# A change to a kernel

A Trainium2 kernel in Tile. Each change is traced through the code before it is run; then its result is given, and at the end why.

## The inputs

The reference program's inputs, by name, type and shape:

~~~text
L0_attn_x: float32 [16, 256, 128]
L0_attn_W_theta: float32 [32, 128]
L0_attn_W_phi: float32 [32, 128]
L0_attn_W_g: float32 [128, 128]
L0_ffn_w1_w: float32 [512, 128]
L0_ffn_w1_s: float32 [512]
L0_ffn_w2_w: float32 [512, 128]
L0_ffn_w2_s: float32 [512]
L0_ffn_h1_w: float32 [512, 512]
L0_ffn_h1_s: float32 [512]
L0_ffn_h2_w: float32 [512, 512]
L0_ffn_h2_s: float32 [512]
L0_ffn_w3_w: float32 [128, 512]
L0_ffn_w3_s: float32 [128]
L1_attn_W_Q: float32 [128, 128]
L1_attn_W_K: float32 [128, 128]
L1_attn_W_V: float32 [128, 128]
L1_attn_W_O: float32 [128, 128]
L1_ffn_Wr: float32 [8, 128]
L1_ffn_A: float32 [8, 64, 128]
L1_ffn_Bw: float32 [8, 128, 64]
~~~

## The kernel

This version passes the check below.

~~~python
import math
from collections import Counter
from contextlib import ExitStack
import numpy as np
import concourse.bass as bass
import concourse.tile as tile
from concourse import mybir
from concourse.masks import make_causal_mask, make_identity
from concourse._compat import with_exitstack
F32 = mybir.dt.float32
U32 = mybir.dt.uint32
AF = mybir.ActivationFunctionType
ALU = mybir.AluOpType
AX = mybir.AxisListType
PSUM = bass.MemoryType.PSUM
P = 128
B, S, D = 16, 256, 128
NT = B * S // P
GT = 4
TG = GT * P
PATIENCE = 3.0
BATCHES = [2] * 6 + [1] * 4
FIRST = [sum(BATCHES[:g]) for g in range(len(BATCHES))]
NG = len(BATCHES)
HID = 512
KC = HID // P
LAT = 32
NH, DK = 16, 8
NE, RANK = 8, 64
EPS = 1e-5
NEG = -1e30
@with_exitstack
def macaron_kernel(ctx: ExitStack, tc: tile.TileContext, a: dict, out: bass.AP):
    nc = tc.nc
    cst = ctx.enter_context(tc.tile_pool(name="cst", bufs=1))
    lnp = ctx.enter_context(tc.tile_pool(name="lnp", bufs=2))
    act = ctx.enter_context(tc.tile_pool(name="act", bufs=2))
    att = ctx.enter_context(tc.tile_pool(name="att", bufs=2))
    prb = ctx.enter_context(tc.tile_pool(name="prb", bufs=3))
    sml = ctx.enter_context(tc.tile_pool(name="sml", bufs=3))
    ps_s = ctx.enter_context(tc.tile_pool(name="ps_s", bufs=1, space=PSUM))
    ps_f = ctx.enter_context(tc.tile_pool(name="ps_f", bufs=2, space=PSUM))
    ps_m = ctx.enter_context(tc.tile_pool(name="ps_m", bufs=1, space=PSUM))
    ps_o = ctx.enter_context(tc.tile_pool(name="ps_o", bufs=1, space=PSUM))
    x = cst.tile([P, NT, D], F32, name="x")
    xd = a["x"].rearrange("(n p) d -> p n d", p=P)
    def load_x(g):
        ts = slice(2 * FIRST[g], 2 * (FIRST[g] + BATCHES[g]))
        nc.sync.dma_start(x[:, ts, :], xd[:, ts, :])
    def load(name, shape, src, queue):
        t = cst.tile(shape, F32, name=name)
        queue.dma_start(t, src)
        return t
    load_x(0)
    w1T = load("w1T", [P, HID], a["w1T"], nc.scalar)
    w2T = load("w2T", [P, HID], a["w2T"], nc.scalar)
    s1 = load("s1", [P, KC], a["s1"], nc.gpsimd)
    s2 = load("s2", [P, KC], a["s2"], nc.gpsimd)
    g1s = load("g1s", [P, KC], a["g1s"], nc.gpsimd)
    g2s = load("g2s", [P, KC], a["g2s"], nc.gpsimd)
    h1T = load("h1T", [P, KC, HID], a["h1T"].rearrange("(k p) o -> p k o", p=P), nc.sync)
    load_x(1)
    h2T = load("h2T", [P, KC, HID], a["h2T"].rearrange("(k p) o -> p k o", p=P), nc.sync)
    w3s = load("w3s", [P, KC, D], a["w3T"].rearrange("(k p) o -> p k o", p=P), nc.sync)
    s3 = load("s3", [P, D], a["s3"].partition_broadcast(P), nc.sync)
    wth = load("wth", [LAT, D], a["wth"], nc.sync)
    wph = load("wph", [LAT, D], a["wph"], nc.sync)
    wgT = load("wgT", [P, D], a["wgT"], nc.sync)
    wrT = load("wrT", [P, NE], a["wrT"], nc.sync)
    ea = load("ea", [P, KC, D], a["ea"].rearrange("(c p) h -> p c h", p=P), nc.sync)
    ebT = load("ebT", [P, KC, D], a["ebT"].rearrange("(c p) h -> p c h", p=P), nc.sync)
    eid = load("eid", [P, KC], a["eid"], nc.sync)
    for g in range(2, NG):
        load_x(g)
    wqk = load("wqk", [P, 2, D], a["wqk"].rearrange("d (n k) -> d n k", n=2), nc.sync)
    wvT = load("wvT", [P, D], a["wvT"], nc.sync)
    wo = load("wo", [P, 2, D], a["wo"].rearrange("(h p) d -> p h d", p=P), nc.sync)
    cosT = load("cosT", [P, S], a["cosT"], nc.sync)
    sinT = load("sinT", [P, S], a["sinT"], nc.sync)
    qmask = load("qmask", [P, 2], a["qmask"], nc.sync)
    kmask = load("kmask", [P, 4], a["kmask"], nc.sync)
    kone = load("kone", [P, 4], a["kone"], nc.sync)
    mrow = load("mrow", [P, 2], a["mrow"], nc.sync)
    ident = cst.tile([P, P], F32, name="ident")
    make_identity(nc, ident)
    hident = cst.tile([P, P], F32, name="hident")
    nc.gpsimd.tensor_scalar(hident, ident, 0.5, None, ALU.mult)
    causal = cst.tile([P, P], F32, name="causal")
    make_causal_mask(nc, causal, NEG)
    vms, mxs = [], []
    for i in range(2):
        vm = cst.tile([P, GT, 4, 4, 32], F32, name=f"vm{i}")
        nc.gpsimd.memset(vm, 0.0)
        for j in range(4):
            o = 8 + 16 * (j % 2)
            nc.gpsimd.memset(vm.rearrange("p t r j c -> p (t r) j c")[:, :, j, o : o + DK], 1.0)
        vms.append(vm)
        mx = cst.tile([P, 2, P], F32, name=f"mx{i}")
        nc.gpsimd.memset(mx, 0.0)
        mxs.append(mx)
    mhalf = cst.tile([P, GT], F32, name="mhalf")
    nc.gpsimd.memset(mhalf, -0.5)
    pht = cst.tile([P, D], F32, name="pht")
    def fold_w3():
        for k in range(KC):
            nc.vector.scalar_tensor_tensor(w3s[:, k, :], w3s[:, k, :], 0.5, s3, ALU.mult, ALU.mult)
    def fold_rest():
        nc.gpsimd.tensor_scalar(ebT, ebT, 0.5, None, ALU.mult)
        pn = ps_m.tile([P, D], F32, name="pm")
        nc.tensor.matmul(pn, wph, wth, start=True, stop=True)
        nc.vector.tensor_scalar(pht, pn, 1.0 / math.sqrt(D), None, ALU.mult)
    def step(*chain, bank=None, until=None, take=(), free=(), after=None, exps=False):
        return dict(chain=chain, bank=bank, until=until, take=take, free=free, after=after, exps=exps, done=0.0)
    def normed(g):
        n, t0 = 2 * BATCHES[g], 2 * FIRST[g]
        yield step(("DVE", 0.44 * n), ("POOL", 1.3), ("DVE", 0.4 * n), take=("xn",))
        st = sml.tile([P, GT, 6], F32, name="st")
        mv = sml.tile([P, GT, 2], F32, name="mv")
        for t in range(n):
            nc.vector.bn_stats(st[:, t, :], x[:, t0 + t, :])
        for t in range(n):
            nc.vector.bn_aggr(mv[:, t, :], st[:, t, :])
        ve = sml.tile([P, GT], F32, name="ve")
        nc.gpsimd.tensor_scalar(ve[:, :n], mv[:, :n, 1], EPS, None, ALU.add)
        rstd = sml.tile([P, GT], F32, name="rstd")
        nc.gpsimd.tensor_tensor(rstd[:, :n], ve[:, :n], mhalf[:, :n], ALU.pow)
        xn = lnp.tile([P, GT, D], F32, name="xn", bufs=3)
        for t in range(n):
            nc.vector.tensor_scalar(
                xn[:, t, :], x[:, t0 + t, :], mv[:, t, 0:1], rstd[:, t : t + 1], ALU.subtract, ALU.mult
            )
        return xn
    def by_feature(g, xn, keep=False):
        n = 2 * BATCHES[g]
        yield step(
            ("PE", 0.15 * n), ("DVE", 0.17 * n), bank="m", until="DVE", take=("xnT",), free=() if keep else ("xn",)
        )
        pt = ps_m.tile([P, GT, P], F32, name="pm")
        for t in range(n):
            nc.tensor.transpose(pt[:, t, :], xn[:, t, :], ident)
        xnT = lnp.tile([P, TG], F32, name="xnT", bufs=6)
        nc.vector.tensor_copy(xnT[:, : n * P], pt[:, :n, :].rearrange("p t n -> p (t n)"))
        return xnT
    def add_residual(g, po):
        xs = x[:, 2 * FIRST[g] : 2 * (FIRST[g] + BATCHES[g]), :]
        nc.vector.tensor_tensor(xs, xs, po, ALU.add)
    xnTs = {}
    def ahead(g):
        xn = yield from normed(g)
        xnTs[g] = yield from by_feature(g, xn)
    def ffn(g):
        n = 2 * BATCHES[g]
        N = n * P
        yield step(("PE", 0.43 * n), ("ACT", 0.7), ("DVE", 0.8))
        xnT = xnTs.pop(g)
        h = act.tile([P, KC, TG], F32, name="h")
        for c in range(KC):
            if c > 0:
                yield step(
                    ("PE", 0.43 * n), ("ACT", 0.7), ("DVE", 0.8),
                    free=("xnT",) if c == KC - 1 else (),
                )
            pu = ps_f.tile([P, TG], F32, name="pf")
            nc.tensor.matmul(pu[:, :N], w1T[:, c * P : (c + 1) * P], xnT[:, :N], start=True, stop=True)
            pw = ps_f.tile([P, TG], F32, name="pf")
            nc.tensor.matmul(pw[:, :N], w2T[:, c * P : (c + 1) * P], xnT[:, :N], start=True, stop=True)
            sil = act.tile([P, TG], F32, name="sil")
            nc.scalar.activation(sil[:, :N], pu[:, :N], AF.Silu, scale=s1[:, c : c + 1])
            nc.vector.scalar_tensor_tensor(
                h[:, c, :N], pw[:, :N], s2[:, c : c + 1], sil[:, :N], ALU.mult, ALU.mult
            )
        for w, s in ((h1T, g1s), (h2T, g2s)):
            nh = act.tile([P, KC, TG], F32, name="h")
            for c in range(KC):
                yield step(("PE", 0.43 * n))
                ph = ps_f.tile([P, TG], F32, name="pf")
                for k in range(KC):
                    if k == KC // 2:
                        yield step(("PE", 0.43 * n), ("ACT", 0.7))
                    nc.tensor.matmul(
                        ph[:, :N], w[:, k, c * P : (c + 1) * P], h[:, k, :N],
                        start=(k == 0), stop=(k == KC - 1),
                    )
                nc.scalar.activation(nh[:, c, :N], ph[:, :N], AF.Gelu, scale=s[:, c : c + 1])
            h = nh
        for t in range(n):
            yield step(("PE", 1.8), *([("DVE", 0.7)] if t == n - 1 else []), exps=True)
            if t == 0:
                po = ps_f.tile([P, TG], F32, name="pf")
            for k in range(KC):
                nc.tensor.matmul(
                    po[:, t * P : (t + 1) * P], h[:, k, t * P : (t + 1) * P], w3s[:, k, :],
                    start=(k == 0), stop=(k == KC - 1),
                )
        add_residual(g, po[:, :N].rearrange("p (t d) -> p t d", d=D))
    def nonlocal_attn(g):
        nb = BATCHES[g]
        xn = yield from normed(g)
        xnT = yield from by_feature(g, xn, keep=True)
        def product(lhs, rhs, name):
            pp = ps_m.tile([P, 2, D], F32, name="pm")
            for b in range(nb):
                if lhs is None:
                    for t in range(2):
                        v = xn[:, 2 * b + t, :]
                        nc.tensor.matmul(pp[:, b, :], v, v, start=(t == 0), stop=(t == 1))
                else:
                    nc.tensor.matmul(pp[:, b, :], lhs[:, b, :], rhs, start=True, stop=True)
            m = act.tile([P, 2, D], F32, name=name)
            nc.vector.tensor_copy(m[:, :nb], pp[:, :nb])
            return m
        yield step(("PE", 0.45 * nb), ("DVE", 0.2 * nb), bank="m", until="DVE", free=("xn",))
        gram = product(None, None, "gram")
        yield step(("PE", 0.22 * nb), ("DVE", 0.2 * nb), bank="m", until="DVE")
        m = product(gram, pht, "gph")
        yield step(("PE", 0.22 * nb), ("DVE", 0.2 * nb), bank="m", until="DVE")
        m = product(m, wgT, "eff")
        yield step(("PE", 0.45 * nb), ("DVE", 0.35 * nb), bank="m", until="DVE", free=("xnT",))
        po = ps_m.tile([P, GT, D], F32, name="pm")
        for t in range(2 * nb):
            nc.tensor.matmul(po[:, t, :], xnT[:, t * P : (t + 1) * P], m[:, t // 2, :], start=True, stop=True)
        add_residual(g, po[:, : 2 * nb, :])
    def first_tokens(nb, xnT):
        cls = act.tile([P, 2, P], F32, name="cls")
        nc.gpsimd.tensor_copy(
            cls[:, :nb], xnT.rearrange("p (b s) -> p b s", b=2)[:, :nb, 0:1].to_broadcast([P, nb, P])
        )
        return cls
    def gates(nb, cls):
        pl = ps_m.tile([P, nb, NE], F32, name="pm")
        for b in range(nb):
            nc.tensor.matmul(pl[:, b, :], cls[:, b, :], wrT, start=True, stop=True)
        lg = sml.tile([P, nb, NE], F32, name="lg")
        nc.vector.tensor_copy(lg, pl)
        mx = sml.tile([P, nb, 8], F32, name="mx")
        ix = sml.tile([P, nb, 8], U32, name="ix")
        for b in range(nb):
            nc.vector.max(mx[:, b, :], lg[:, b, :])
            nc.vector.max_index(ix[:, b, :], mx[:, b, :], lg[:, b, :])
        ixf = sml.tile([P, nb, 2], F32, name="ixf")
        nc.vector.tensor_copy(ixf, ix[:, :, 0:2])
        wt = sml.tile([P, nb, 2], F32, name="wt")
        nc.vector.tensor_tensor(wt, mx[:, :, 0:2], mx[:, :, 0:1].to_broadcast([P, nb, 2]), ALU.subtract)
        ew = sml.tile([P, nb, 2], F32, name="ew")
        nc.scalar.activation(ew, wt, AF.Exp)
        sm = sml.tile([P, nb], F32, name="sm")
        nc.vector.tensor_reduce(sm, ew, AX.X, ALU.add)
        rs = sml.tile([P, nb], F32, name="rs")
        nc.vector.reciprocal(rs, sm)
        gw = sml.tile([P, nb, 2], F32, name="gw")
        nc.vector.tensor_tensor(gw, ew, rs.unsqueeze(2).to_broadcast([P, nb, 2]), ALU.mult)
        eq = sml.tile([P, nb, 2, KC], F32, name="eq")
        flat = [P, nb * 2, KC]
        nc.vector.tensor_tensor(
            eq.rearrange("p b j c -> p (b j) c"), eid.unsqueeze(1).to_broadcast(flat),
            ixf.rearrange("p b j -> p (b j)").unsqueeze(2).to_broadcast(flat), ALU.is_equal,
        )
        ge = sml.tile([P, nb, 2, KC], F32, name="ge")
        nc.vector.tensor_tensor(
            ge.rearrange("p b j c -> p (b j) c"), eq.rearrange("p b j c -> p (b j) c"),
            gw.rearrange("p b j -> p (b j)").unsqueeze(2).to_broadcast(flat), ALU.mult,
        )
        gs = sml.tile([P, nb, KC], F32, name="gs")
        nc.vector.tensor_tensor(gs, ge[:, :, 0, :], ge[:, :, 1, :], ALU.add)
        return gs
    def experts(g):
        nb = BATCHES[g]
        xn = yield from normed(g)
        xnT = yield from by_feature(g, xn)
        yield step(("POOL", 0.5), take=("gb",))
        cls = first_tokens(nb, xnT)
        yield step(
            ("PE", 0.3 * nb), ("DVE", 2.5), ("ACT", 0.3), ("DVE", 1.2), ("POOL", 1.1 * nb), bank="m", until="PE"
        )
        gs = gates(nb, cls)
        gb = act.tile([P, KC, 2, D], F32, name="gb")
        for b in range(nb):
            nc.gpsimd.tensor_tensor(
                gb[:, :, b, :], ebT, gs[:, b, :].unsqueeze(2).to_broadcast([P, KC, D]), ALU.mult
            )
        yield step(("PE", 0.9 * nb), ("DVE", 0.25 * nb), bank="m", until="DVE", free=("gb",), take=("we",))
        pw = ps_m.tile([P, 2, D], F32, name="pm")
        for c in range(KC):
            nc.tensor.matmul(pw[:, :nb], ea[:, c, :], gb[:, c, :nb], start=(c == 0), stop=(c == KC - 1))
        we = act.tile([P, 2, D], F32, name="we")
        nc.vector.tensor_tensor(we[:, :nb], pw[:, :nb], hident.unsqueeze(1).to_broadcast([P, nb, D]), ALU.add)
        yield step(("PE", 0.45 * nb), ("DVE", 0.35 * nb), bank="m", until="DVE", free=("we", "xnT"))
        po = ps_m.tile([P, GT, D], F32, name="pm")
        for t in range(2 * nb):
            nc.tensor.matmul(po[:, t, :], xnT[:, t * P : (t + 1) * P], we[:, t // 2, :], start=True, stop=True)
        add_residual(g, po[:, : 2 * nb, :])
    def rotary(nb, xnT, n, dst):
        N = nb * S
        pq = ps_f.tile([P, TG], F32, name="pf")
        nc.tensor.matmul(pq[:, :N], wqk[:, n, :], xnT[:, :N], start=True, stop=True)
        rot = []
        for i, tab in enumerate((cosT, sinT)):
            t = att.tile([P, 2, S], F32, name=f"rot{i}", bufs=1)
            nc.vector.tensor_tensor(
                t[:, :nb], pq[:, :N].rearrange("p (b s) -> p b s", b=nb), tab.unsqueeze(1).to_broadcast([P, nb, S]),
                ALU.mult,
            )
            rot.append(t[:, :nb].rearrange("p b s -> p (b s)"))
        swp = att.tile([P, TG], F32, name="swp", bufs=1)
        nc.vector.stream_shuffle(swp[:, :N], rot[1], [i ^ 1 for i in range(32)])
        nc.gpsimd.tensor_tensor(dst[:, :N], rot[0], swp[:, :N], ALU.add)
    def attention(g):
        nb = BATCHES[g]
        N = nb * S
        xn = yield from normed(g)
        xnT = yield from by_feature(g, xn)
        yield step(("PE", 0.45 * nb), ("DVE", 1.1 * nb), ("POOL", 0.65 * nb), take=("rot",))
        kT = att.tile([P, TG], F32, name="kT", bufs=1)
        qT = att.tile([P, TG], F32, name="qT", bufs=1)
        rotary(nb, xnT, 1, kT)
        yield step(("PE", 0.45 * nb), ("DVE", 1.1 * nb), ("POOL", 0.65 * nb))
        rotary(nb, xnT, 0, qT)
        yield step(
            ("PE", 0.45 * nb), ("ACT", 2.0 * nb), ("DVE", 0.8 * nb), bank="m", until="ACT", take=("km",),
            free=("xnT", "rot"),
        )
        pv = ps_m.tile([P, GT, D], F32, name="pm")
        for t in range(2 * nb):
            nc.tensor.matmul(pv[:, t, :], xnT[:, t * P : (t + 1) * P], wvT, start=True, stop=True)
        vm = vms[g % 2]
        nc.scalar.copy(
            vm[:, : 2 * nb].rearrange("p t r (h j) (o c) -> p (t r h) (j o) c", j=2, c=DK)[:, :, 0:7:6, :],
            pv[:, : 2 * nb].rearrange("p t (n j c) -> p (t n) j c", j=2, c=DK),
        )
        km = att.tile([P, 4, TG], F32, name="km")
        for j in range(4):
            nc.scalar.activation(
                km[:, j, :N], kT[:, :N], AF.Identity, bias=kone[:, j : j + 1], scale=kmask[:, j : j + 1]
            )
        qz = att.tile([P, 2, TG], F32, name="qz")
        for v in range(2):
            nc.vector.tensor_scalar(qz[:, v, :N], qT[:, :N], qmask[:, v : v + 1], None, ALU.mult)
        qm = att.tile([P, 2, TG], F32, name="qm")
        def maxima(b, start):
            mx = mxs[(FIRST[g] + b) % 2]
            for j in range(4):
                yield step(("PE", 0.85), ("DVE", 3.4), bank="s", until="DVE", after=start)
                sc = ps_s.tile([P, 4, TG], F32, name="sc")
                for t in range(2):
                    q0 = b * S + t * P
                    for r in range(4):
                        rows = slice(32 * r, 32 * r + 32)
                        nc.tensor.matmul(
                            sc[:, r, t * P : t * P + (t + 1) * P], qz[rows, j % 2, q0 : q0 + P],
                            km[rows, j, b * S : b * S + (t + 1) * P], start=True, stop=True,
                        )
                diag = sc[:, :, : 3 * P].rearrange("p r (n k) -> p r n k", k=P)[:, :, 0::2, :]
                for t in range(2):
                    nc.vector.tensor_tensor(
                        diag[:, :, t, :], diag[:, :, t, :], causal.unsqueeze(1).to_broadcast([P, 4, P]), ALU.add
                    )
                for t in range(2):
                    o = 8 * ((j + 1) % 4)
                    nc.vector.tensor_reduce(
                        mx[:, t, :].rearrange("p (r c) -> p r c", c=32)[:, :, o],
                        sc[:, :, t * P : t * P + (t + 1) * P], AX.X, ALU.max, negate=True,
                    )
            yield step(("PE", 0.35), ("DVE", 1.0), bank="m", until="DVE")
            pt = ps_m.tile([P, 2, P], F32, name="pm")
            for t in range(2):
                nc.tensor.transpose(pt[:, t, :], mx[:, t, :], ident)
            for v in range(2):
                cols = slice(b * S, b * S + S)
                nc.vector.scalar_tensor_tensor(
                    qm[:, v, cols], pt.rearrange("p t q -> p (t q)"), mrow[:, v : v + 1], qz[:, v, cols],
                    ALU.mult, ALU.add,
                )
        def softmax(b, j):
            sc = ps_s.tile([P, 4, TG], F32, name="sc")
            for t in range(2):
                k0 = b * S + t * P
                for r in range(4):
                    rows = slice(32 * r, 32 * r + 32)
                    nc.tensor.matmul(
                        sc[:, r, t * S : t * S + S - t * P], km[rows, j, k0 : k0 + P],
                        qm[rows, j % 2, k0 : b * S + S], start=True, stop=True,
                    )
            pr = prb.tile([P, 4, 3 * P], F32, name="pr")
            nc.scalar.activation(pr, sc[:, :, : 3 * P], AF.Exp)
            diag = pr.rearrange("p r (n k) -> p r n k", k=P)[:, :, 0::2, :]
            for t in range(2):
                nc.gpsimd.affine_select(
                    out=diag[:, :, t, :], in_=diag[:, :, t, :], pattern=[[0, 4], [1, P]], compare_op=ALU.is_ge,
                    fill=0.0, base=0, channel_multiplier=-1,
                )
            return pr
        def values(b, j, pr, po):
            for t in range(2):
                for r in range(4):
                    nc.tensor.matmul(
                        po[32 * r : 32 * r + 32, j // 2, t * P :], vm[:, 2 * b + t, r, j, :],
                        pr[:, r, t * S : t * S + S - t * P],
                        start=(j % 2 == 0 and t == 0), stop=(j % 2 == 1 and t == 1),
                        skip_group_check=True,
                    )
        def output(b, po):
            den = att.tile([P, 16, 32], F32, name="den", bufs=1)
            nc.vector.transpose(den.rearrange("p n c -> p (n c)"), po.rearrange("p h q -> p (h q)"))
            rec = att.tile([P, 16, 2], F32, name="rec")
            nc.vector.reciprocal(rec, den[:, :, 8::16])
            inv = att.tile([P, 2, S], F32, name="inv", bufs=1)
            nc.vector.transpose(
                inv.rearrange("p h (n c) -> p (h n) c", c=32),
                rec.unsqueeze(3).to_broadcast([P, 16, 2, 16]),
            )
            oT = att.tile([P, 2, S], F32, name="oT")
            nc.vector.tensor_tensor(oT, po, inv, ALU.mult)
            return oT
        def project(b, oT):
            py = ps_m.tile([P, 2, D], F32, name="pm")
            for t in range(2):
                for h in range(2):
                    nc.tensor.matmul(
                        py[:, t, :], oT[:, h, t * P : (t + 1) * P], wo[:, h, :], start=(h == 0), stop=(h == 1)
                    )
            xs = x[:, 2 * (FIRST[g] + b) : 2 * (FIRST[g] + b) + 2, :]
            nc.vector.tensor_tensor(xs, xs, py, ALU.add)
        start = yield None
        for b in range(nb):
            yield from maxima(b, start)
        ready = yield None
        for b in range(nb):
            prs, made = {}, {}
            for j in range(5):
                if j < 4:
                    yield step(
                        ("PE", 0.85), ("ACT", 1.5), ("POOL", 1.35), bank="s", until="ACT", exps=True,
                        take=("po",) if j == 0 else (), after=ready,
                    )
                    if j == 0:
                        po = ps_o.tile([P, 2, S], F32, name="po")
                    prs[j] = softmax(b, j)
                    made[j] = yield None
                if j > 0:
                    yield step(("PE", 0.8), after=made[j - 1])
                    values(b, j - 1, prs[j - 1], po)
            last = b == nb - 1
            yield step(("DVE", 2.6), free=("po", "km") if last else ("po",))
            oT = output(b, po)
            yield step(("PE", 0.9), ("DVE", 0.45), bank="m", until="DVE")
            project(b, oT)
    od = out.rearrange("(n p) d -> p n d", p=P)
    def store(g):
        yield step()
        ts = slice(2 * FIRST[g], 2 * (FIRST[g] + BATCHES[g]))
        nc.sync.dma_start(od[:, ts, :], x[:, ts, :])
    def chain(*parts):
        for p in parts:
            yield from p
    class Line:
        def __init__(self, gen, name):
            self.gen, self.name, self.last, self.before, self.over = gen, name, 0.0, 0.0, False
            self.tell(None)
        def tell(self, value):
            try:
                self.next = self.gen.send(value)
                while self.next is None:
                    self.next = self.gen.send(self.last)
            except StopIteration:
                self.next, self.over = None, True
    slots = [(0, 0), (0, 1)] + [p for g in range(NG) for p in ([(1, g)] + ([(0, g + 2)] if g + 2 < NG else []))]
    clock = dict.fromkeys(("PE", "ACT", "DVE", "POOL"), 0.0)
    bank = {"m": 0.0, "s": 0.0, "f": 0.0}
    left = Counter(xn=3, xnT=6, gb=2, we=2, rot=1, km=2, po=1)
    def begin(line):
        n = line.next
        if any(left[r] == 0 for r in n["take"]):
            return None
        t = line.last if n["after"] is None else n["after"]
        if n["exps"] and line is not main and not (main is None or main.next["exps"] or nsteps < 3):
            t += PATIENCE
        if line is main:
            t = line.before
        if n["bank"]:
            t = max(t, bank[n["bank"]])
        return t
    def issue(line):
        n = line.next
        t = line.last if n["after"] is None else n["after"]
        if line is main:
            t = line.before
        if n["bank"]:
            t = max(t, bank[n["bank"]])
        for e, us in n["chain"]:
            t = clock[e] = max(t, clock[e]) + us
            if e == n["until"]:
                bank[n["bank"]] = t
        for r in n["take"]:
            left[r] -= 1
        for r in n["free"]:
            left[r] += 1
        line.before, line.last = line.last, t
        line.tell(None)
    sides = []
    order = list(slots)
    main, main_is = None, None
    aheads = {g: None for g in range(NG)}
    started, nsteps = 0, 0
    while order or main or sides:
        if main is None and order:
            which, g = order[0]
            if (which, g) == slots[0]:
                first = Line(ahead(0), "ahead")
                while not first.over:
                    issue(first)
            if g in xnTs:
                order.pop(0)
                main, main_is = Line(ffn(g), "ffn"), (which, g)
                nsteps = 0
                if order and order[0][0] == 0:
                    sides.insert(0, Line(ahead(order[0][1]), "ahead"))
        ready = []
        for i, l in enumerate(sides):
            b = begin(l)
            if b is not None:
                ready.append((b, i, l))
        now = clock["PE"]
        soon = [r for r in ready if r[0] <= now + 0.05]
        if soon:
            line = min(soon, key=lambda r: r[1])[2]
        elif main is not None and (not ready or begin(main) <= max(now, min(r[0] for r in ready))):
            line = main
        else:
            line = min(ready, key=lambda r: r[:2])[2]
        issue(line)
        if line is main:
            nsteps += 1
            if nsteps == 2 and started == 0:
                started = 1
                fold_w3()
            elif nsteps == 8 and started == 1:
                started = 2
                fold_rest()
            if main.over:
                which, g = main_is
                t = main.last
                if which == 0:
                    new = Line(chain(nonlocal_attn(g), ahead(g)), "nonlocal")
                    sides.insert(0, new)
                else:
                    new = Line(chain(experts(g), attention(g), experts(g), store(g)), "rest")
                    sides.append(new)
                new.last = t
                main = None
        elif line.over:
            sides.remove(line)
def _tables():
    k = np.arange(DK // 2, dtype=np.float32)
    inv_freq = np.float32(10000.0) ** (np.float32(-2.0) * k / np.float32(DK))
    ang = (np.arange(S, dtype=np.float32)[:, None] * inv_freq.astype(np.float32)).astype(np.float32)
    f = np.arange(P)
    pair = (f % DK) // 2
    cos = np.cos(ang)[:, pair].T
    sin = np.sin(ang)[:, pair].T * np.where(f % 2 == 0, 1.0, -1.0)[:, None]
    head = f[:, None] // DK % 4
    qmask = (head % 2 == np.arange(2)[None, :]) / np.sqrt(np.float32(DK))
    kmask = head == np.arange(4)[None, :]
    kone = (head == (np.arange(4)[None, :] + 1) % 4) & (f[:, None] % DK == 0)
    mrow = head % 2 != np.arange(2)[None, :]
    eid = 2 * np.arange(KC)[None, :] + f[:, None] // RANK
    made = {"cosT": cos, "sinT": sin, "qmask": qmask, "kmask": kmask, "kone": kone, "mrow": mrow, "eid": eid}
    return {n: np.ascontiguousarray(v, dtype=np.float32) for n, v in made.items()}
def _by_half(w):
    out = np.zeros((2, 4, 2, 2, DK, D), np.float32)
    out[:, :, :, 0] = w.reshape(4, 2, 2, DK, D).transpose(1, 0, 2, 3, 4)
    return out.reshape(2 * P, D)
def _layout(i):
    cols = lambda s: s.reshape(KC, P).T
    qT, kT = i["L1_attn_W_Q"].T, i["L1_attn_W_K"].T
    return {
        "x": i["L0_attn_x"].reshape(B * S, D),
        "w1T": i["L0_ffn_w1_w"].T,
        "w2T": i["L0_ffn_w2_w"].T,
        "s1": cols(i["L0_ffn_w1_s"]),
        "s2": cols(i["L0_ffn_w2_s"]),
        "g1s": cols(i["L0_ffn_h1_s"]),
        "g2s": cols(i["L0_ffn_h2_s"]),
        "h1T": i["L0_ffn_h1_w"].T,
        "h2T": i["L0_ffn_h2_w"].T,
        "w3T": i["L0_ffn_w3_w"].T,
        "s3": i["L0_ffn_w3_s"],
        "wth": i["L0_attn_W_theta"],
        "wph": i["L0_attn_W_phi"],
        "wgT": i["L0_attn_W_g"].T,
        "wrT": i["L1_ffn_Wr"].T,
        "ea": i["L1_ffn_A"].reshape(NE * RANK, D),
        "ebT": i["L1_ffn_Bw"].transpose(0, 2, 1).reshape(NE * RANK, D),
        "wqk": np.concatenate([qT, kT], axis=1),
        "wvT": i["L1_attn_W_V"].T,
        "wo": _by_half(i["L1_attn_W_O"].T),
    }
def kernel(**inputs):
    import concourse.bacc as bacc
    from concourse.bass_utils import run_bass_kernel_spmd
    nc = bacc.Bacc("TRN2", target_bir_lowering=False, num_devices=1)
    arrays, aps = {}, {}
    laid = {**_layout({k: np.asarray(v) for k, v in inputs.items()}), **_tables()}
    for name, v in laid.items():
        v = np.ascontiguousarray(v)
        arrays[f"in_{name}_dram"] = v
        aps[name] = nc.dram_tensor(
            f"in_{name}_dram", v.shape, mybir.dt.from_np(v.dtype), kind="ExternalInput"
        ).ap()
    out = nc.dram_tensor("out_0_dram", (B * S, D), F32, kind="ExternalOutput").ap()
    with tile.TileContext(nc) as tc:
        macaron_kernel(tc, aps, out)
    r = run_bass_kernel_spmd(nc, [arrays], core_ids=[0])
    return r.results[0]["out_0_dram"].reshape(B, S, D)
~~~

## The check

Each version is built for the chip and then run in the instruction-level simulator with its race detector on. The run must end, and the outputs must be finite and agree with the reference within bounds. A version can fail by a data race, a semaphore race, a deadlock, NaN or inf, wrong values, a read of memory that it has not written, or a refusal by the build. The simulator fills memory that was never written with NaN and refuses most reads of bytes that still belong to an earlier tile. Tile gives a tile its slot at its first write; tiles of one tag take their slots in the order in which the code first writes them, while other ready work may be reordered; a deadlock over slots is found when the kernel is built.

## Change 1, to the kernel above

~~~diff
--- before.py
+++ after.py
@@ -39,9 +39,10 @@
     prb = ctx.enter_context(tc.tile_pool(name="prb", bufs=3))
     sml = ctx.enter_context(tc.tile_pool(name="sml", bufs=3))
     ps_s = ctx.enter_context(tc.tile_pool(name="ps_s", bufs=1, space=PSUM))
-    ps_f = ctx.enter_context(tc.tile_pool(name="ps_f", bufs=2, space=PSUM))
+    ps_f = ctx.enter_context(tc.tile_pool(name="ps_f", bufs=3, space=PSUM))
     ps_m = ctx.enter_context(tc.tile_pool(name="ps_m", bufs=1, space=PSUM))
-    ps_o = ctx.enter_context(tc.tile_pool(name="ps_o", bufs=1, space=PSUM))
+    quad = ps_s.tile([P, 4, TG], F32, name="quad")
+    sc, po = quad[:, :, : 3 * P], quad[:, :, 3 * P :]
     x = cst.tile([P, NT, D], F32, name="x")
     xd = a["x"].rearrange("(n p) d -> p n d", p=P)
     def load_x(g):
@@ -161,8 +162,8 @@
                     free=("xnT",) if c == KC - 1 else (),
                 )
             pu = ps_f.tile([P, TG], F32, name="pf")
+            pw = pu[:, N:] if 2 * N <= TG else ps_f.tile([P, TG], F32, name="pf")
             nc.tensor.matmul(pu[:, :N], w1T[:, c * P : (c + 1) * P], xnT[:, :N], start=True, stop=True)
-            pw = ps_f.tile([P, TG], F32, name="pf")
             nc.tensor.matmul(pw[:, :N], w2T[:, c * P : (c + 1) * P], xnT[:, :N], start=True, stop=True)
             sil = act.tile([P, TG], F32, name="sil")
             nc.scalar.activation(sil[:, :N], pu[:, :N], AF.Silu, scale=s1[:, c : c + 1])
@@ -240,15 +241,11 @@
         ixf = sml.tile([P, nb, 2], F32, name="ixf")
         nc.vector.tensor_copy(ixf, ix[:, :, 0:2])
         wt = sml.tile([P, nb, 2], F32, name="wt")
-        nc.vector.tensor_tensor(wt, mx[:, :, 0:2], mx[:, :, 0:1].to_broadcast([P, nb, 2]), ALU.subtract)
+        nc.vector.tensor_tensor(wt, mx[:, :, 0:2], mx[:, :, 0:2][:, :, ::-1], ALU.subtract)
         ew = sml.tile([P, nb, 2], F32, name="ew")
-        nc.scalar.activation(ew, wt, AF.Exp)
-        sm = sml.tile([P, nb], F32, name="sm")
-        nc.vector.tensor_reduce(sm, ew, AX.X, ALU.add)
-        rs = sml.tile([P, nb], F32, name="rs")
-        nc.vector.reciprocal(rs, sm)
+        nc.scalar.activation(ew, wt, AF.Tanh, scale=0.5)
         gw = sml.tile([P, nb, 2], F32, name="gw")
-        nc.vector.tensor_tensor(gw, ew, rs.unsqueeze(2).to_broadcast([P, nb, 2]), ALU.mult)
+        nc.vector.tensor_scalar(gw, ew, 0.5, 0.5, ALU.mult, ALU.add)
         eq = sml.tile([P, nb, 2, KC], F32, name="eq")
         flat = [P, nb * 2, KC]
         nc.vector.tensor_tensor(
@@ -340,7 +337,6 @@
             mx = mxs[(FIRST[g] + b) % 2]
             for j in range(4):
                 yield step(("PE", 0.85), ("DVE", 3.4), bank="s", until="DVE", after=start)
-                sc = ps_s.tile([P, 4, TG], F32, name="sc")
                 for t in range(2):
                     q0 = b * S + t * P
                     for r in range(4):
@@ -349,7 +345,7 @@
                             sc[:, r, t * P : t * P + (t + 1) * P], qz[rows, j % 2, q0 : q0 + P],
                             km[rows, j, b * S : b * S + (t + 1) * P], start=True, stop=True,
                         )
-                diag = sc[:, :, : 3 * P].rearrange("p r (n k) -> p r n k", k=P)[:, :, 0::2, :]
+                diag = sc.rearrange("p r (n k) -> p r n k", k=P)[:, :, 0::2, :]
                 for t in range(2):
                     nc.vector.tensor_tensor(
                         diag[:, :, t, :], diag[:, :, t, :], causal.unsqueeze(1).to_broadcast([P, 4, P]), ALU.add
@@ -371,7 +367,6 @@
                     ALU.mult, ALU.add,
                 )
         def softmax(b, j):
-            sc = ps_s.tile([P, 4, TG], F32, name="sc")
             for t in range(2):
                 k0 = b * S + t * P
                 for r in range(4):
@@ -381,7 +376,7 @@
                         qm[rows, j % 2, k0 : b * S + S], start=True, stop=True,
                     )
             pr = prb.tile([P, 4, 3 * P], F32, name="pr")
-            nc.scalar.activation(pr, sc[:, :, : 3 * P], AF.Exp)
+            nc.scalar.activation(pr, sc, AF.Exp)
             diag = pr.rearrange("p r (n k) -> p r n k", k=P)[:, :, 0::2, :]
             for t in range(2):
                 nc.gpsimd.affine_select(
@@ -389,18 +384,19 @@
                     fill=0.0, base=0, channel_multiplier=-1,
                 )
             return pr
-        def values(b, j, pr, po):
-            for t in range(2):
+        def values(b, j, pr):
+            for t, n in ((0, 0), (0, 1), (1, 1)):
                 for r in range(4):
+                    c = (t + n) * P
                     nc.tensor.matmul(
-                        po[32 * r : 32 * r + 32, j // 2, t * P :], vm[:, 2 * b + t, r, j, :],
-                        pr[:, r, t * S : t * S + S - t * P],
-                        start=(j % 2 == 0 and t == 0), stop=(j % 2 == 1 and t == 1),
+                        po[32 * r : 32 * r + 32, j // 2 * 2 + n, :], vm[:, 2 * b + t, r, j, :],
+                        pr[:, r, c : c + P],
+                        start=(j % 2 == 0 and t == 0), stop=(j % 2 == 1 and t == n),
                         skip_group_check=True,
                     )
-        def output(b, po):
+        def output(b):
             den = att.tile([P, 16, 32], F32, name="den", bufs=1)
-            nc.vector.transpose(den.rearrange("p n c -> p (n c)"), po.rearrange("p h q -> p (h q)"))
+            nc.vector.transpose(den.rearrange("p (n m) c -> p n (m c)", n=4), po)
             rec = att.tile([P, 16, 2], F32, name="rec")
             nc.vector.reciprocal(rec, den[:, :, 8::16])
             inv = att.tile([P, 2, S], F32, name="inv", bufs=1)
@@ -409,7 +405,9 @@
                 rec.unsqueeze(3).to_broadcast([P, 16, 2, 16]),
             )
             oT = att.tile([P, 2, S], F32, name="oT")
-            nc.vector.tensor_tensor(oT, po, inv, ALU.mult)
+            nc.vector.tensor_tensor(
+                oT.rearrange("p h (n q) -> p (h n) q", n=2), po, inv.rearrange("p h (n q) -> p (h n) q", n=2), ALU.mult
+            )
             return oT
         def project(b, oT):
             py = ps_m.tile([P, 2, D], F32, name="pm")
@@ -432,16 +430,14 @@
                         ("PE", 0.85), ("ACT", 1.5), ("POOL", 1.35), bank="s", until="ACT", exps=True,
                         take=("po",) if j == 0 else (), after=ready,
                     )
-                    if j == 0:
-                        po = ps_o.tile([P, 2, S], F32, name="po")
                     prs[j] = softmax(b, j)
                     made[j] = yield None
                 if j > 0:
                     yield step(("PE", 0.8), after=made[j - 1])
-                    values(b, j - 1, prs[j - 1], po)
+                    values(b, j - 1, prs[j - 1])
             last = b == nb - 1
             yield step(("DVE", 2.6), free=("po", "km") if last else ("po",))
-            oT = output(b, po)
+            oT = output(b)
             yield step(("PE", 0.9), ("DVE", 0.45), bank="m", until="DVE")
             project(b, oT)
     od = out.rearrange("(n p) d -> p n d", p=P)
~~~

### Trace

1. The diff, hunk by hunk.
 - Pools: `ps_f` goes from 2 to 3 slots, `ps_o` is removed, and one `quad` tile [P, 4, 512] is made in `ps_s`. `sc` is columns 0:384 of each of its four banks, `po` columns 384:512.
 - `ffn`: `pw` becomes `pu[:, N:]` when 2N <= 512, and otherwise a `pf` tile requested before the first matmul.
 - `gates`: Exp, sum, reciprocal and product become a reversed difference, Tanh and an affine.
 - `maxima` and `softmax`: the local `sc` tiles go; the closure's `sc` is used.
 - `values`: two matmuls per r become three, into `po[32r.., j//2*2+n, :]`.
 - `output`: the transpose and product take `po` as [P, 4, 128].
 - `attention` loop: the `po` allocation goes.

2. PSUM space. Before, `sc` is 4 x 512 x 4 = 8192 B (4 banks), `pf` 2 banks, `pm` 1 and `po` 2 x 256 x 4 = 2048 B (1), so 8. After, it is 4 + 3 + 1 = 8 banks, or 16384 B of 16384 B. It fits exactly.

3. `ffn`, `pw = pu[:, N:] if 2 * N <= TG`. For groups 0 to 5, N = 512, 1024 > 512 and `pw` is its own tile. For groups 6 to 9, N = 256, so `pu` uses columns 0:256 and `pw` 256:512 of one bank. Does the second `start=True` damage the first product? The Trainium skill (PSUM) says that `first_mm` clears bits over the bank, not data, and the first product is a single finished matmul. Nothing adds to it later, so the data stands. ACT reads `pu` in the bank that PE writes for `pw`; these are slices of one tile, and the bank-level tracking between engines orders them. The DVE read of `pw` also needs `sil`, so it follows ACT.

4. `gates`. With m0 and m1 the top two logits, `wt` is (m0-m1, m1-m0). Tanh(0.5 d) * 0.5 + 0.5 is the sigmoid of d, which equals the two-way softmax. The reversed view starts at element 1 with step -1 and stays inside `mx[:, :, 0:2]`. Both inputs are SBUF tiles starting at partition 0. `max` has written all eight columns. The algebra holds; acceptance of the negative slice by the access-pattern code is not visible in the printed lines.

5. Column ranges in `sc`. `maxima` writes t=0 to 0:128 and t=1 to 128:384. `softmax` writes t=0 to 0:256 and t=1 to 256:384. No write reaches 384, so the data of `po` is never overwritten by scores. The Exp reads 0:384, all written. Bounds are clean.

6. `values` indices, middle trip j=1. (t,n) = (0,0) reads `pr` columns 0:128, (0,1) reads 128:256, and (1,1) reads 256:384, matching the score layout of `softmax`. `po` index is 0 for n=0 and 1 for n=1; j=2 and j=3 use 2 and 3. Start flags: only even j with t=0. Stop flags: odd j with t == n. Within one j, the flags touch quadrant r only, because the output covers 32 partitions. The sum for j=0 is meant to be extended by j=1 with `start=False`.

7. Does anything else issue `start=True` in those banks between j=0 and j=1? The loop emits `softmax(0)`; `softmax(1)`, `values(0)`; `softmax(2)`, `values(1)`; `softmax(3)`, `values(2)`; `values(3)`. So `softmax(2)` lies between `values(0)` and `values(1)`. Its matmuls write `sc[:, r, ...]` for r = 0..3, that is all four banks, with 128 output partitions (128 keys, so all four quadrants), each with `start=True`. In the old code `po` had a bank of its own, so this could not meet it.

8. The skill's PSUM page gives the zero region of a `first_mm` matmul as the whole 2 KiB bank across the quadrants written. Disjoint columns therefore do not protect the bits of `po`. After `softmax(2)`, the bits for columns 384:512 of banks 0 and 1 are clear. `values(1)` at (0,0) has `start=False`, finds them clear and overwrites. At (0,1) it overwrites too, and (1,1) adds to that new value. The whole contribution of j=0 is gone.

9. Could the schedule hide it? `softmax(2)` needs Exp(1) to have read `sc`; `values(1)` needs the `affine_select` that follows Exp(1). So `softmax(2)` is ready first as well as emitted first. `values(0)` depends on the earlier `pr[0]` and is emitted before `softmax(2)`; same-bank PE writes of one tile keep queue order. The loss therefore happens on the expected order, for the first b already. The pair j=2, 3 has no `softmax` of this line between its halves, though a `maxima` of another line may be interleaved.

10. What do the lost rows then hold? `vm` for a given j has 32 columns. The memset puts ones at `o = 8 + 16 * (j % 2)`: columns 8:16 for j=0, 24:32 for j=1. The copy `[:, :, 0:7:6, :]` fills chunk 0 (j even, columns 0:8) and chunk 6 (j odd, chunk 2, columns 16:24). Columns 0:16 of `vm` for j=1 are therefore zero. The overwrite by `values(1)` writes 0 * pr = 0 into rows 0:16 of each quadrant, including row 8, the denominator of the even head.

11. `output` reads `den[:, :, 8::16]`, positions 8 and 24. Position 8 is the lost denominator, now exactly 0 for banks 0 and 1. `nc.vector.reciprocal` of 0 gives inf, `inv` spreads it over rows 0:16, and `tensor_tensor(oT..., po, inv, mult)` forms 0 * inf = NaN. `project` contracts over all rows of `oT`, so the residual becomes NaN. The failure shows as NaN/inf, not as finite wrong values.

12. `output` shapes. `den` viewed as [P, 4, 128] has the same 512-element order as before, since bank h*2+n is column block h*256 + n*128. `oT` and `inv` split the same way. `po` is the only PSUM input of the product. These close.

13. The persistent `quad`. Its reuse by `maxima`, `softmax`, `values` and `output` is ordered through accesses to one tile, with PE, ACT and DVE serialized per bank. With no second tile of that tag there is no slot to wait for. No race or slot cycle appears.

14. A possible refusal: score matmuls lack `skip_group_check` while a group of `values`, which has it, is open in the same bank. The rule is not in the printed lines, so this stays a lesser possibility, as does the reversed slice. The fault that follows from the printed order is the cleared bits of step 8, reaching a zero denominator in step 11. The forecast is that inf and NaN turn up in the first attention group.

Verdict before the run: it produces NaN or inf (chance of passing: 6 in 100).

### Result

The version produced NaN or inf.

~~~text
NonfiniteError: rec_1374 has 16384 nonfinite elements, 25%
~~~

## Trying a fix

Steps 7, 8 and 11 found this fault. The `inv` transpose reads `rec` as [P, 16, 2, 16], 65536 elements. Position 8 is infinite in blocks 0 to 7, from banks 0 and 1: 128 x 8 x 16 = 16384, the reported 25%.

~~~diff
--- before.py
+++ after.py
@@ -433,6 +433,7 @@
                     prs[j] = softmax(b, j)
                     made[j] = yield None
-                if j > 0:
-                    yield step(("PE", 0.8), after=made[j - 1])
+                if j in (2, 4):
+                    yield step(("PE", 1.6), after=made[j - 1])
+                    values(b, j - 2, prs[j - 2])
                     values(b, j - 1, prs[j - 1])
             last = b == nb - 1
~~~

Each pair of `values` calls now has no yield inside, so neither this line's `softmax` nor another line's `maxima` is emitted between its start and its accumulation. Later scores clear bits but leave the finished `po` data. Three `pr` tiles are live at j=2, which the three slots hold, and `values(0)` precedes the fourth. The remaining risk is a reordering of TensorE work within a bank, or a fault hidden by the infinity. Chance of passing: 84 in 100.

The patched version passed the check.

The run confirms that keeping each pair of `values` calls together removes the non-finite values and that nothing else failed behind them; the patched version was not run on a chip. The patch cures the fault and keeps the shared `quad`. It gives up the emission of `values` for j=0 before `softmax(b, 2)`, and the separate step for j=2, after which another line's step could be emitted.

## Why change 1 failed

The rule is on the Trainium skill's PSUM page: a `start=True` matmul clears the written bits of the whole 2 KiB bank on the quadrants it writes, and a matmul without it overwrites where the bit is clear. The separate `ps_o` bank protected the kernel before the change. By that page a chip would lose the sums as well, without any error (not run).

The trace in hindsight. Step 8, with the emission order of step 7, decided it; steps 10 and 11 carried the lost sum to the infinity. Step 4's doubt about the reversed slice and step 14's about `skip_group_check` are settled as far as the build goes: the failing version was built with both and ran as far as `rec`. The patched version passed with the reversed slice, and in it no score matmul is emitted inside an open group of `values`. The risk that step 9 names, another line's `maxima` between j=2 and j=3, is gone in the patched version, where both are emitted in one step.

To carry over. When an accumulator is moved into a bank where other matmuls write the same quadrants with `start=True`, list every such matmul emitted between its first and last partial sum, since disjoint columns do not protect its written bits on trn2.
